# A change to a kernel

A Trainium2 kernel in Tile for eight cores. Each change is traced through the code before it is run; then its result is given, and at the end why.

## The inputs

From the reference program:

~~~python
kernel_name = 'mk_seq_postln_d1_jaxref_r8_bfee4a'
_drawn_inputs = setup_float32
def setup_float32(seed: int=0):
    np.random.seed(seed)
    _w = jnp.asarray
    def _L0_attn_setup():
        import jax, jax.numpy as jnp
        import numpy as np
        B, L, D, H = (2, 256, 128, 16)
        C = D // H
        SCALE = 1.0 / np.sqrt(D).astype(np.float32)
        key = jax.random.key(0)
        ks = jax.random.split(key, 5)
        return {'x': jax.random.normal(ks[0], (B, L, D), dtype=jnp.float32), 'w_qkv': jax.random.normal(ks[1], (3 * D, D), dtype=jnp.float32) * (1.0 / np.sqrt(D)), 'b_qkv': jax.random.normal(ks[2], (3 * D,), dtype=jnp.float32) * 0.02, 'w_o': jax.random.normal(ks[3], (D, D), dtype=jnp.float32) * (1.0 / np.sqrt(D)), 'b_o': jax.random.normal(ks[4], (D,), dtype=jnp.float32) * 0.02}
    _L0_attn_in = _L0_attn_setup()
    def _L0_ffn_setup():
        import jax, jax.numpy as jnp
        import numpy as np
        NUM_EXPERTS = 8
        N_EMBD = 128
        D_FF = 4 * N_EMBD
        B, S = (4, 256)
        key = jax.random.key(0)
        ks = jax.random.split(key, 6)
        x = jax.random.normal(ks[0], (B, S, N_EMBD), dtype=jnp.float32)
        gate_w = jax.random.normal(ks[1], (N_EMBD, NUM_EXPERTS), dtype=jnp.float32) * 0.02
        w1 = jax.random.normal(ks[2], (NUM_EXPERTS, N_EMBD, D_FF), dtype=jnp.float32) * 0.02
        b1 = jnp.zeros((NUM_EXPERTS, D_FF), dtype=jnp.float32)
        w2 = jax.random.normal(ks[3], (NUM_EXPERTS, D_FF, N_EMBD), dtype=jnp.float32) * 0.02
        b2 = jnp.zeros((NUM_EXPERTS, N_EMBD), dtype=jnp.float32)
        return {'x': x, 'gate_w': gate_w, 'w1': w1, 'b1': b1, 'w2': w2, 'b2': b2}
    _L0_ffn_in = _L0_ffn_setup()
    _d = {'L0_attn_x': _L0_attn_in['x'], 'L0_attn_w_qkv': _L0_attn_in['w_qkv'], 'L0_attn_b_qkv': _L0_attn_in['b_qkv'], 'L0_attn_w_o': _L0_attn_in['w_o'], 'L0_attn_b_o': _L0_attn_in['b_o'], 'L0_ffn_gate_w': _L0_ffn_in['gate_w'], 'L0_ffn_w1': _L0_ffn_in['w1'], 'L0_ffn_b1': _L0_ffn_in['b1'], 'L0_ffn_w2': _L0_ffn_in['w2'], 'L0_ffn_b2': _L0_ffn_in['b2']}
    _x0 = _d['L0_attn_x']
    _d['L0_attn_x'] = jax.random.normal(jax.random.fold_in(jax.random.key(0), 1), (8, 512, 128), dtype=_x0.dtype)
    del _x0
    return _d
def setup_float32(seed=0):
    import zlib
    import numpy as np
    out = dict(_drawn_inputs(seed))
    spreads = {'L0_ffn_b1': (0.0, 0.8), 'L0_ffn_b2': (0.0, 0.477)}
    factors = {'L0_attn_b_qkv': 4.89,
     'L0_attn_b_o': 5.421,
     'L0_ffn_gate_w': 3.068,
     'L0_ffn_w1': 6.179,
     'L0_ffn_w2': 5.617}
    for name, (base, spread) in spreads.items():
        noise = np.random.default_rng([zlib.crc32(name.encode()), seed]).standard_normal(out[name].shape)
        drawn = base * np.exp(spread * noise) if base else spread * noise
        out[name] = jnp.asarray(drawn.astype(out[name].dtype))
    for name, factor in factors.items():
        out[name] = (out[name] * factor).astype(out[name].dtype)
    return out
def setup_inputs():
    return {k: jnp.asarray(v).astype(jnp.bfloat16) for k, v in setup_float32(0).items()}
~~~

## The kernel

This version passes the check below. Parts that the changes do not touch are left out, as marked.

~~~python
import numpy as np
import concourse.bass as bass
import concourse.tile as tile
from concourse import mybir
from concourse.libnrt import get_dma_mask_from_physical, PhysicalAddress, ArmIdentity
BF = mybir.dt.bfloat16
F16 = mybir.dt.float16
F32 = mybir.dt.float32
I32 = mybir.dt.int32
U32 = mybir.dt.uint32
AF = mybir.ActivationFunctionType
OP = mybir.AluOpType
AX = mybir.AxisListType
ET = mybir.EngineType
SCALE = float(1.0 / np.sqrt(128.0))
EPS = 1e-5
CAP = 96
NS = 3
SAFE = 36.0
def input_shard_spec():
    return {"L0_attn_x": (("core_a", "core_b", "hbm"), None, None)}
def phys_of(arm, logical):
    for k in range(128):
        a = ArmIdentity(arm.node_id_4 * 128 + k, n=512 if arm.node_id_4 else 128)
        if a.logical == logical:
            return k
    raise AssertionError
def kernel(tc, ins, outs):
    nc = tc.nc
    out = outs[0]
    x = ins["L0_attn_x"]
    wqkv, bqkv = ins["L0_attn_w_qkv"], ins["L0_attn_b_qkv"]
    wo, bo = ins["L0_attn_w_o"], ins["L0_attn_b_o"]
    gw, w1, b1, w2, b2 = (ins["L0_ffn_" + k] for k in ("gate_w", "w1", "b1", "w2", "b2"))
    ar = np.arange(128)
    cf = np.zeros((128, 3 * 128 + 4 + 8 + 8), np.float32)
    cf[:, 0:128] = np.eye(128)
    cf[:, 128:256] = ar[:, None] < ar[None, :]
    cf[:, 256:384] = (ar[:, None] // 8) == (ar[None, :] // 8)
    for i in range(4):
        cf[:, 384 + i] = ((ar // 8) % 4 == i)
    for e in range(8):
        cf[:, 388 + e] = ar + CAP * e
        cf[0, 396 + e] = CAP * e
    cf_d = nc.inline_tensor(cf, name="constf")
    from contextlib import ExitStack
    with ExitStack() as st:
        P1 = st.enter_context(tc.tile_pool(name="p1", bufs=1))
# ... lines 49 to 56 stand in the diff
        x_sb = T([128, 4, 128], BF, "x_sb")
        nc.sync.dma_start(out=x_sb[:], in_=x[0].rearrange("(p t) d -> p t d", p=128))
        wq_sb = T([128, 3, 128], BF, "wq_sb")
        nc.scalar.dma_start(out=wq_sb[:], in_=wqkv[:, :].rearrange("(t p) d -> p t d", p=128))
        bq_sb = T([128, 3], BF, "bq_sb")
        nc.sync.dma_start(out=bq_sb[:], in_=bqkv[:].rearrange("(t p) -> p t", p=128))
        cst = T([128, 404], F32, "cst")
        nc.sync.dma_start(out=cst[:], in_=cf_d[:, :])
        wo_sb = T([128, 128], BF, "wo_sb")
        nc.sync.dma_start(out=wo_sb[:], in_=wo[:, :])
        gw_sb = T([128, 8], BF, "gw_sb")
        nc.sync.dma_start(out=gw_sb[:], in_=gw[:, :])
        w1_sb = T([128, 8, 512], BF, "w1_sb")
        nc.sync.dma_start(out=w1_sb[:], in_=w1[:, :, :].rearrange("e p f -> p e f"))
        bo_sb = T([128, 1], BF, "bo_sb")
        nc.sync.dma_start(out=bo_sb[:], in_=bo[:].rearrange("(e o) -> e o", o=1))
        b1r = T([128, 8, 512], BF, "b1r")
        w2_sb = T([128, 8, 4, 128], BF, "w2_sb")
# ... lines 75 to 118 stand in the diff
                nc.tensor.transpose(ps[:, n * 128:(n + 1) * 128], s, idb[:])
            copy(dst, ps[:, 0:128 * len(srcs)])
        xT = T([128, 512], BF, "xT")
        wT = T([128, 384], BF, "wT")
# ... lines 123 to 142 stand in the diff
                sl = slice(mc * 128, (mc + 1) * 128)
                nc.tensor.matmul(psv[:, sl], lhsT=xT[:, sl], rhs=wT[:, 256:384], start=True, stop=True)
            for i in range(4):
                src = psv[:].rearrange("p (m j c) -> p m j c", m=4, j=4)[:, :, :, 8 * i:8 * i + 8]
                dst = vz[:, i].rearrange("p m (j c) -> p m j c", j=4)[:, :, :, 8 * i:8 * i + 8]
                nc.vector.tensor_copy(dst, src)
                if i < 3:
                    nc.vector.tensor_scalar(kTm[:, i + 1, :], kT[:], cst[:, 385 + i:386 + i], None, op0=OP.mult)
        WG = T([128, 136], BF, "WG")
        WGl = T([128, 8], BF, "WGl")
        XG = T([128, 136], BF, "XG")
        brow = T([128, 136], BF, "brow")
        csn = T([128, 8], F32, "csn")
        trib = T([128, 128], BF, "trib")
# ... lines 157 to 179 stand in the diff
            nc.tensor.matmul(psg[:, 0:8], lhsT=wo_sb[:], rhs=gw_sb[:], start=True, stop=True)
            nc.tensor.matmul(psg[:, 8:16], lhsT=onesb[:], rhs=gw_sb[:], start=True, stop=True)
            nc.vector.tensor_copy(WG[:, 128:136], psg[:, 0:8])
            nc.vector.tensor_tensor(WGl[:], psg[:, 0:8], WG[:, 128:136], op=OP.subtract)
            nc.vector.tensor_scalar(csn[:], psg[:, 8:16], -1.0, None, op0=OP.mult)
        def derived_b():
            psb = psM.tile([1, 136], F32, name="ps_br", tag="m")
            kw = dict(skip_group_check=True)
            nc.tensor.matmul(psb[:, 0:128], lhsT=bo_sb[:], rhs=idb[:], start=True, stop=False, **kw)
            nc.tensor.matmul(psb[:, 128:136], lhsT=bo_sb[:], rhs=gw_sb[:], start=False, stop=False, **kw)
            nc.tensor.matmul(psb[:, 128:136], lhsT=bq_sb[:, 2:3], rhs=WGl[:], start=False, stop=False, **kw)
            nc.tensor.matmul(psb[:], lhsT=bq_sb[:, 2:3], rhs=WG[:], start=False, stop=True, **kw)
            nc.vector.tensor_copy(brow[0:1, :], psb[:])
            nc.vector.tensor_tensor(brow[32:33, :], psb[:], brow[0:1, :], op=OP.subtract)
        def guard(n):
            ps = psM.tile([128, 512], F32, name="ps_bd", tag="m")
            nc.tensor.matmul(ps[:], lhsT=blkb[:], rhs=sq[:, n, :], start=True, stop=True)
            nc.vector.tensor_reduce(mm[:, n:n + 1], ps[:], axis=AX.X, op=OP.max)
# ... lines 198 to 206 stand in the diff
            ps = psM.tile([128, 512], F32, name="ps_w1", tag="m")
            nc.tensor.matmul(ps[:], lhsT=nones[:], rhs=w1_sb[:, e, :], start=True, stop=False)
            nc.tensor.matmul(ps[:], lhsT=onr128[:], rhs=b1r[:, e, :], start=False, stop=True)
            return ps
# ... lines 211 to 220 stand in the diff
        def qk(u):
            c, i, jp = u // 8, (u // 2) % 4, u % 2
            S = psS.tile([128, 2, 512], F32, name="S")
            for mc in range(4):
                for hh in range(2):
                    r = slice(32 * (2 * jp + hh), 32 * (2 * jp + hh) + 32)
                    nc.tensor.matmul(S[:, hh, mc * 128:(mc + 1) * 128], lhsT=kTm[r, i, mc * 128:(mc + 1) * 128],
                                     rhs=qT[r, c * 128:(c + 1) * 128], start=True, stop=True,
                                     tile_position=(32 * (2 * jp + hh), 0))
            pt = PP.tile([128, 2, 512], BF, name="pt")
            nc.scalar.activation(pt[:], S[:], AF.Exp, scale=SCALE)
            return pt
        def av(nd, i, pts):
            kw = dict(skip_group_check=True)
            if i == 0:
                for j in range(4):
                    r = slice(32 * j, 32 * j + 32)
                    nc.tensor.matmul(nd[r, 0:256], lhsT=z32[:, 0:32], rhs=z32[:, 0:256], start=True, stop=False,
                                     tile_position=(0, 32 * j), **kw)
            for mc in range(4):
                for dn in range(2):
                    for j in range(4):
                        r = slice(32 * j, 32 * j + 32)
                        nc.tensor.matmul(nd[r, dn * 128:(dn + 1) * 128],
                                         lhsT=onz[:, i, :] if dn else vz[:, i, mc, r],
                                         rhs=pts[j // 2][:, j % 2, mc * 128:(mc + 1) * 128], start=False, stop=False,
                                         tile_position=(0, 32 * j), **kw)
            if i == 3:
                for j in range(4):
                    r = slice(32 * j, 32 * j + 32)
                    nc.tensor.matmul(nd[r, 0:256], lhsT=z32[:, 0:32], rhs=z32[:, 0:256], start=False, stop=True,
                                     tile_position=(0, 32 * j), **kw)
        def norm(t, nd, fast):
            rc = PW.tile([128, 128], F32, name="rc")
            if fast:
                lg = PW.tile([128, 128], F32, name="lg")
                nc.scalar.activation(lg[:], nd[:, 128:256], AF.Ln)
                nc.scalar.activation(rc[:], lg[:], AF.Exp, scale=-1.0)
            else:
                nc.vector.reciprocal(rc[:], nd[:, 128:256])
            nc.vector.tensor_tensor(headsT[:, t * 128:(t + 1) * 128], nd[:, 0:128], rc[:], op=OP.mult)
        def z_mm(t, xt=None, ht=None):
            sl = slice(t * 128, (t + 1) * 128)
            xt = xT[:, sl] if xt is None else xt
            ht = headsT[:, sl] if ht is None else ht
            pz = psM.tile([128, 136], F32, name="ps_z", tag="m")
            kw = dict(skip_group_check=True)
            nc.tensor.matmul(pz[:], lhsT=xt, rhs=XG[:], start=True, stop=False, **kw)
            nc.tensor.matmul(pz[:], lhsT=onr[:], rhs=brow[:], start=False, stop=False, **kw)
            nc.tensor.matmul(pz[:, 128:136], lhsT=ht, rhs=WGl[:], start=False, stop=False, **kw)
            nc.tensor.matmul(pz[:], lhsT=ht, rhs=WG[:], start=False, stop=True, **kw)
            return pz
        def ln_stats(src):
            bs = PW.tile([128, 6], F32, name="bs")
            nc.vector.bn_stats(bs[:], src)
            mv = PW.tile([128, 2], F32, name="mv")
            nc.vector.bn_aggr(mv[:], bs[:])
            ve = PW.tile([128, 1], F32, name="ve")
            nc.vector.tensor_scalar(ve[:], mv[:, 1:2], EPS, None, op0=OP.add)
            rs = PW.tile([128, 1], F32, name="rs")
            nc.gpsimd.tensor_tensor(rs[:], ve[:], mhalf[:], op=OP.pow)
            return mv, rs
        def onehot(t, pz, mv):
            L = PW.tile([128, 8], F32, name="L")
            nc.vector.scalar_tensor_tensor(L[:], csn[:], mv[:, 0:1], pz[:, 128:136], op0=OP.mult, op1=OP.add)
            mx = PW.tile([128, 8], F32, name="mx")
            nc.vector.max(mx[:], L[:])
            ix = PW.tile([128, 8], U32, name="ix")
# ... lines 289 to 291 left out
            nc.vector.tensor_scalar(oh[:, t, :], iota8[:], ixf[:], None, op0=OP.is_equal)
            return L, mx
        def x1_out(t, pz, mv, rs, which):
            dst = x1b if which == 0 else x1
            nc.vector.tensor_scalar(dst[:, t, :], pz[:, 0:128], mv[:, 0:1], rs[:], op0=OP.subtract, op1=OP.mult)
        def prob_pow(L, mx, rs):
            Ls = PW.tile([128, 8], F32, name="Ls")
            nc.vector.tensor_scalar(Ls[:], L[:], mx[:, 0:1], rs[:], op0=OP.subtract, op1=OP.mult)
            ex = PW.tile([128, 8], F32, name="ex")
            nc.gpsimd.tensor_tensor(ex[:], ebase[:], Ls[:], op=OP.pow)
            return ex
        def prob_sum(t, ex):
            sm = PW.tile([128, 1], F32, name="sm")
            nc.vector.reduce_sum(sm[:], ex[:], axis=AX.X)
            nc.vector.reciprocal(pw_[:, t:t + 1], sm[:])
        def post_dve(t, pz):
            mv, rs = ln_stats(pz[:, 0:128])
            L, mx = onehot(t, pz, mv)
            x1_out(t, pz, mv, rs, 0)
            x1_out(t, pz, mv, rs, 1)
            return prob_pow(L, mx, rs)
        def rank_mm(t):
            pk = psM.tile([128, 8], F32, name="ps_k", tag="m")
            nc.tensor.matmul(pk[:], lhsT=onr[:], rhs=baser[:], start=True, stop=False)
            for tt in range(t):
                nc.tensor.matmul(pk[:], lhsT=onesb[:], rhs=oh[:, tt, :], start=False, stop=False)
            nc.tensor.matmul(pk[:], lhsT=trib[:], rhs=oh[:, t, :], start=False, stop=True)
            return pk
        def rank_dve(t, pk):
            jk = PW.tile([128, 8], F32, name="jk")
            pos = PW.tile([128, 1], F32, name="pos")
            nc.vector.scalar_tensor_tensor(jk[:], pk[:], 1.0, oh[:, t, :], op0=OP.mult, op1=OP.mult, accum_out=pos[:])
            nc.vector.tensor_scalar(perm[:, t, :], iosl[:], pos[:], None, op0=OP.is_equal)
            dp = PW.tile([128, 128], F16, name="dp")
            nc.vector.tensor_scalar(dp[:], id16[:], pos[:], None, op0=OP.mult)
            return dp
        def pos_bc(t, dp):
            pp = psM.tile([128, 128], F32, name="ps_p", tag="m")
# ... lines 330 to 337 stand in the diff
        def gather_mm(h):
            ps = psM.tile([128, H], F32, name="ps_g", tag="m")
            for t in range(NS):
                nc.tensor.matmul(ps[:], lhsT=x1b[:, t, :], rhs=perm[:, t, h * H:(h + 1) * H],
                                 start=(t == 0), stop=(t == NS - 1))
            return ps
        def gather_ev(h, ps):
            nc.vector.tensor_scalar(xs[:, h * H:(h + 1) * H], ps[:], 1.0, None, op0=OP.add)
        def overflow():
# ... lines 347 to 357 stand in the diff
            for k in range(2):
                e = 2 * e2 + k
                for c in range(4):
                    nc.tensor.matmul(S[:, k, c * CAP:(c + 1) * CAP], lhsT=w1p[:, e, c * 128:(c + 1) * 128],
                                     rhs=xs[:, e * CAP:(e + 1) * CAP], start=True, stop=True)
            nc.scalar.activation(hs[:, 2 * e2:2 * e2 + 2].rearrange("p a b c -> p a (b c)"), S[:, :, 0:4 * CAP], AF.Gelu)
        ysb = T([128, 8, 128], BF, "ysb")
        def ffn2_sparse_mm(ps, h, ks):
            for k in ks:
                e = 4 * h + k
                for c in range(4):
                    nc.tensor.matmul(ps[0:CAP, k, :], lhsT=hs[:, e, c, :], rhs=w2_sb[:, e, c, :],
                                     start=(c == 0), stop=(c == 3))
        def ffn2_sparse_ev(ps, h):
            nc.vector.tensor_tensor(ysb[0:CAP, 4 * h:4 * h + 4, :], ps[0:CAP], b2bc[0:CAP, 4 * h:4 * h + 4, :], op=OP.add)
        def combine_mm(t):
            ps = psN.tile([128, 128], F32, name="ps_cb", tag="nd")
            for e in range(8):
                nc.tensor.matmul(ps[:], lhsT=permT[0:CAP, e, t * 128:(t + 1) * 128], rhs=ysb[0:CAP, e, :],
                                 start=(e == 0), stop=(e == 7))
            return ps
        def combine_acc(t, ps):
            a = PW.tile([128, 128], F32, name="acc_s")
            nc.vector.scalar_tensor_tensor(a[:], ps[:], pw_[:, t:t + 1], x1[:, t, :], op0=OP.mult, op1=OP.add)
            return a
        def final_out(dst, a, mv, rs):
            nc.vector.tensor_scalar(dst, a[:], mv[:, 0:1], rs[:], op0=OP.subtract, op1=OP.mult)
        x1T = T([128, 128], BF, "x1T")
        def x1_transpose(t):
            ps = psM.tile([128, 128], BF, name="ps_xt", tag="m")
            nc.tensor.transpose(ps[:], x1b[:, t, :], idb[:])
            nc.vector.tensor_scalar(x1T[:], ps[:], 1.0, None, op0=OP.add)
        def ffn1_dense(e2):
            S = psS.tile([128, 2, 512], F32, name="S")
            for k in range(2):
                e = e2 * 2 + k
                for c in range(4):
                    nc.tensor.matmul(S[:, k, c * 128:(c + 1) * 128], lhsT=w1p[:, e, c * 128:(c + 1) * 128],
                                     rhs=x1T[:], start=True, stop=True)
            h = PP.tile([128, 2, 512], BF, name="pt")
            nc.scalar.activation(h[:], S[:], AF.Gelu)
            return h
        def dense_init(t):
            G = PW.tile([128, 8], F32, name="G")
            nc.vector.tensor_scalar(G[:], oh[:, t, :], pw_[:, t:t + 1], None, op0=OP.mult)
            psg = psM.tile([8, 128], F32, name="ps_gt", tag="m")
            nc.tensor.transpose(psg[:], G[:], cst[:, 0:128])
            GT = PW.tile([8, 128], BF, name="GT")
            nc.vector.tensor_copy(GT[:], psg[:])
            psb = psM.tile([128, 128], F32, name="ps_b", tag="m")
            nc.tensor.matmul(psb[:], lhsT=GT[:], rhs=b2_sb[:], start=True, stop=True)
# ... lines 409 to 431 stand in the diff
                    d0 = 32 * j + 8 * i
                    S = psS.tile([128, 2, 512], F32, name="S")
                    nc.tensor.matmul(S[:, 0, :], lhsT=qf[r, :], rhs=kTm[r, i, :], start=True, stop=True,
                                     tile_position=(32 * j, 0))
                    m = PW.tile([128, 1], F32, name="em")
                    nc.vector.reduce_max(m[:], S[:, 0, :], axis=AX.X)
                    nm = PW.tile([128, 1], F32, name="enm")
                    nc.vector.tensor_scalar(nm[:], m[:], -SCALE, None, op0=OP.mult)
                    pe = PP.tile([128, 2, 512], BF, name="pt")
                    dn = PW.tile([128, 1], F32, name="edn")
                    nc.scalar.activation(pe[:, 0, :], S[:, 0, :], AF.Exp, bias=nm[:], scale=SCALE, accum_out=dn[:])
                    rd = PW.tile([128, 1], F32, name="erd")
                    nc.vector.reciprocal(rd[:], dn[:])
                    nc.vector.tensor_scalar(pe[:, 0, :], pe[:, 0, :], rd[:], None, op0=OP.mult)
                    pst = psM.tile([128, 512], BF, name="ps_et", tag="m")
                    for mc in range(4):
                        nc.tensor.transpose(pst[:, mc * 128:(mc + 1) * 128], pe[:, 0, mc * 128:(mc + 1) * 128], idb[:])
                    nc.vector.tensor_copy(pe[:, 1, :], pst[:])
                    for mc in range(4):
                        nc.tensor.matmul(ph[:, d0:d0 + 8], lhsT=pe[:, 1, mc * 128:(mc + 1) * 128],
                                         rhs=vz[:, i, mc, d0:d0 + 8], start=(mc == 0), stop=(mc == 3))
            hb = PW.tile([128, 128], BF, name="hb")
# ... lines 454 to 500 stand in the diff
                    dp[c] = rank_dve(c, pk)
                if c >= 0 and i == 2:
                    pos_bc(c, dp[c])
# ... lines 504 to 573 stand in the diff
~~~

## The check

Each version is built for the chip and then run in the instruction-level simulator with its race detector on. The run must end, and the outputs must be finite and agree with the reference within bounds. A version can fail by a data race, a semaphore race, a deadlock, NaN or inf, wrong values, a read of memory that it has not written, or a refusal by the build. The simulator fills memory that was never written with NaN and refuses most reads of bytes that still belong to an earlier tile. Tile gives a tile its slot at its first write; tiles of one tag take their slots in the order in which the code first writes them, while other ready work may be reordered; a deadlock over slots is found when the kernel is built.

## Change 1, to the kernel above

~~~diff
--- before.py
+++ after.py
@@ -49,8 +49,8 @@
         PW = st.enter_context(tc.tile_pool(name="pw", bufs=3))
         PP = st.enter_context(tc.tile_pool(name="pp", bufs=6))
         psS = st.enter_context(tc.tile_pool(name="psS", bufs=2, space=bass.MemoryType.PSUM))
-        psN = st.enter_context(tc.tile_pool(name="psN", bufs=2, space=bass.MemoryType.PSUM))
-        psM = st.enter_context(tc.tile_pool(name="psM", bufs=2, space=bass.MemoryType.PSUM))
+        psN = st.enter_context(tc.tile_pool(name="psN", bufs=1, space=bass.MemoryType.PSUM))
+        psM = st.enter_context(tc.tile_pool(name="psM", bufs=3, space=bass.MemoryType.PSUM))
         nc.scalar.preload_act_table_set("natural_log_exp_and_others")
         def T(shape, dt, name):
             return P1.tile(shape, dt, name=name)
@@ -75,44 +75,22 @@
         b2_sb = T([8, 128], BF, "b2_sb")
         b2bc = T([128, 8, 128], BF, "b2bc")
         iof = T([128, 128], F32, "iof")
-        nc.gpsimd.iota(iof[:], pattern=[[1, 128]], base=0, channel_multiplier=-1, allow_small_or_imprecise_dtypes=True)
         idb = T([128, 128], BF, "idb")
         z32 = T([128, 512], BF, "z32")
-        nc.vector.memset(z32[:], 0.0)
-        nc.vector.tensor_scalar(idb[:], iof[:], 0.0, None, op0=OP.is_equal)
         onz = T([128, 4, 32], BF, "onz")
-        nc.vector.memset(onz[:], 0.0)
-        for i in range(4):
-            nc.vector.memset(onz[:, i, 8 * i:8 * i + 8], 1.0)
         vz = T([128, 4, 4, 128], BF, "vz")
-        nc.gpsimd.memset(vz[:].rearrange("p a b c -> p (a b c)").bitcast(U32), 0)
-        nc.gpsimd.memset(b1r[:].rearrange("p a b -> p (a b)").bitcast(U32), 0)
-        nc.sync.dma_start(out=b1r[0:1], in_=b1[:, :].rearrange("(o e) f -> o e f", o=1))
-        nc.sync.dma_start(out=w2_sb[:], in_=w2[:, :, :].rearrange("e (c p) d -> p e c d", p=128))
-        nc.sync.dma_start(out=b2_sb[:], in_=b2[:, :])
-        nc.sync.dma_start(out=b2bc[:], in_=b2[:, :].rearrange("(o e) d -> o e d", o=1).broadcast_to([128, 8, 128]))
         nones = T([128, 128], BF, "nones")
-        nc.vector.memset(nones[:], -1.0 / 128)
         onr128 = T([128, 128], BF, "onr128")
-        nc.vector.memset(onr128[:], 0.0)
-        nc.vector.memset(onr128[0:1, :], 1.0 / 128)
         mhalf = T([128, 1], F32, "mhalf")
-        nc.vector.memset(mhalf[:], -0.5)
         ebase = T([128, 8], F32, "ebase")
-        nc.vector.memset(ebase[:], float(np.e))
         onesb = T([128, 128], BF, "onesb")
-        nc.vector.memset(onesb[:], 1.0)
         ones16 = T([128, 128], F16, "ones16")
-        nc.vector.memset(ones16[:], 1.0)
         onr = T([128, 128], BF, "onr")
-        nc.vector.memset(onr[:], 0.0)
-        nc.vector.memset(onr[0:1, :], 1.0)
-        nc.vector.memset(onr[32:33, :], 1.0)
         iota8 = T([128, 8], F32, "iota8")
-        nc.gpsimd.iota(iota8[:], pattern=[[1, 8]], base=0, channel_multiplier=0, allow_small_or_imprecise_dtypes=True)
         iosl = T([128, 8 * CAP], F16, "iosl")
-        nc.gpsimd.iota(iosl[:], pattern=[[1, 8 * CAP]], base=0, channel_multiplier=0, allow_small_or_imprecise_dtypes=True)
-        land = T([128, 8, 4, 128], BF, "land")
+        landA = T([128, 8, NS, 128], BF, "landA")
+        landB = T([128, 8, 128], BF, "landB")
+        bqf = T([128, 3], F32, "bqf")
         def transp(dst, srcs, copy):
             ps = psM.tile([128, 512], BF, name="ps_t", tag="m")
             for n, s in enumerate(srcs):
@@ -123,20 +101,46 @@
         qT = T([128, 512], BF, "qT")
         kT = T([128, 512], BF, "kT")
         kTm = T([128, 4, 512], BF, "kTm")
-        bqf = T([128, 3], F32, "bqf")
         def proj(k):
             ps = psM.tile([128, 512], F32, name="ps_q", tag="m")
             nc.tensor.matmul(ps[:], lhsT=wT[:, k * 128:(k + 1) * 128], rhs=xT[:], start=True, stop=True)
             return ps
-        with tc.manual_schedule(engines={ET.Activation, ET.PE, ET.DVE}):
-            nc.vector.tensor_copy(bqf[:], bq_sb[:])
+        with tc.manual_schedule(engines={ET.Activation, ET.PE, ET.DVE, ET.Pool}):
+            nc.gpsimd.iota(iof[:], pattern=[[1, 128]], base=0, channel_multiplier=-1, allow_small_or_imprecise_dtypes=True)
+            nc.vector.memset(z32[:], 0.0)
+            nc.vector.tensor_scalar(idb[:], iof[:], 0.0, None, op0=OP.is_equal)
+            warm = psS.tile([128, 2, 512], F32, name="S")
+            for k in range(8):
+                nc.tensor.matmul(warm[:, k % 2, :], lhsT=z32[:, 0:128], rhs=z32[:], start=True, stop=True)
+            nc.gpsimd.memset(vz[:].rearrange("p a b c -> p (a b c)").bitcast(U32), 0)
+            nc.gpsimd.tensor_copy(bqf[:], bq_sb[:])
+            nc.vector.memset(onz[:], 0.0)
+            for i in range(4):
+                nc.vector.memset(onz[:, i, 8 * i:8 * i + 8], 1.0)
+            nc.vector.memset(nones[:], -1.0 / 128)
+            nc.vector.memset(onr128[:], 0.0)
+            nc.vector.memset(onr128[0:1, :], 1.0 / 128)
+            nc.vector.memset(mhalf[:], -0.5)
+            nc.vector.memset(ebase[:], float(np.e))
+            nc.vector.memset(onesb[:], 1.0)
+            nc.vector.memset(ones16[:], 1.0)
+            nc.vector.memset(onr[:], 0.0)
+            nc.vector.memset(onr[0:1, :], 1.0)
+            nc.vector.memset(onr[32:33, :], 1.0)
             transp(xT[:], [x_sb[:, t, :] for t in range(4)], nc.vector.tensor_copy)
-            transp(wT[:], [wq_sb[:, t, :] for t in range(3)], nc.scalar.copy)
+            transp(wT[:, 128:256], [wq_sb[:, 1, :]], nc.scalar.copy)
+            transp(wT[:, 0:128], [wq_sb[:, 0, :]], nc.scalar.copy)
             psk = proj(1)
             psq = proj(0)
+            nc.vector.tensor_scalar(kTm[:, 0, :], psk[:], bqf[:, 1:2], cst[:, 384:385], op0=OP.add, op1=OP.mult)
             nc.scalar.activation(qT[:], psq[:], AF.Identity, bias=bqf[:, 0:1])
             nc.scalar.activation(kT[:], psk[:], AF.Identity, bias=bqf[:, 1:2])
-            nc.vector.tensor_scalar(kTm[:, 0, :], psk[:], bqf[:, 1:2], cst[:, 384:385], op0=OP.add, op1=OP.mult)
+            transp(wT[:, 256:384], [wq_sb[:, 2, :]], nc.vector.tensor_copy)
+            nc.gpsimd.memset(b1r[:].rearrange("p a b -> p (a b)").bitcast(U32), 0)
+        nc.sync.dma_start(out=w2_sb[:], in_=w2[:, :, :].rearrange("e (c p) d -> p e c d", p=128))
+        nc.sync.dma_start(out=b2_sb[:], in_=b2[:, :])
+        nc.sync.dma_start(out=b2bc[:], in_=b2[:, :].rearrange("(o e) d -> o e d", o=1).broadcast_to([128, 8, 128]))
+        nc.sync.dma_start(out=b1r[0:1], in_=b1[:, :].rearrange("(o e) f -> o e f", o=1))
         def v_proj():
             psv = psM.tile([128, 512], F32, name="ps_v", tag="m")
             for mc in range(4):
@@ -157,23 +161,29 @@
         blkb = T([128, 128], BF, "blkb")
         id16 = T([128, 128], F16, "id16")
         baser = T([128, 8], BF, "baser")
-        flag = T([1, 1], I32, "flag")
-        fb = T([1, 1], F32, "fb")
+        flag = T([128, 1], I32, "flag")
+        fmask = T([128, 64], U32, "fmask")
+        yoX = T([128, 4, 128], BF, "yoX")
+        fb = T([128, 1], F32, "fb")
         w1p = T([128, 8, 512], BF, "w1p")
         sq = T([128, 2, 512], BF, "sq")
         mm = T([128, 2], F32, "mm")
-        bd = T([128, 1], BF, "bd")
+        bd = T([128, 1], F32, "bd")
         def pool_consts():
+            nc.gpsimd.tensor_copy(blkb[:], cst[:, 256:384])
+            nc.gpsimd.tensor_tensor(sq[:, 0, :], qT[:], qT[:], op=OP.mult)
+            nc.gpsimd.tensor_tensor(sq[:, 1, :], kT[:], kT[:], op=OP.mult)
+            nc.gpsimd.memset(brow[:], 0.0)
             nc.gpsimd.tensor_scalar(XG[:, 0:128], cst[:, 0:128], 2.0, None, op0=OP.mult)
             nc.gpsimd.tensor_scalar(XG[:, 128:136], gw_sb[:], 2.0, None, op0=OP.mult)
-            nc.gpsimd.memset(brow[:], 0.0)
+            nc.gpsimd.iota(iota8[:], pattern=[[1, 8]], base=0, channel_multiplier=0, allow_small_or_imprecise_dtypes=True)
+            nc.gpsimd.iota(iosl[:], pattern=[[1, 8 * CAP]], base=0, channel_multiplier=0, allow_small_or_imprecise_dtypes=True)
             nc.gpsimd.tensor_copy(trib[:], cst[:, 128:256])
             nc.gpsimd.tensor_copy(baser[:], cst[:, 396:404])
             nc.gpsimd.tensor_copy(id16[:], cst[:, 0:128])
-            nc.gpsimd.tensor_copy(blkb[:], cst[:, 256:384])
-            nc.gpsimd.tensor_tensor(sq[:, 0, :], qT[:], qT[:], op=OP.mult)
-            nc.gpsimd.tensor_tensor(sq[:, 1, :], kT[:], kT[:], op=OP.mult)
-            nc.gpsimd.memset(land[:].rearrange("p a b c -> p (a b c)").bitcast(U32), 0)
+            nc.gpsimd.memset(landA[:].rearrange("p a b c -> p (a b c)").bitcast(U32), 0)
+            nc.gpsimd.memset(yoX[:].rearrange("p a b -> p (a b)").bitcast(U32), 0)
+            nc.gpsimd.memset(landB[:].rearrange("p a b -> p (a b)").bitcast(U32), 0)
         def derived_a():
             transp(WG[:, 0:128], [wo_sb[:]], nc.vector.tensor_copy)
             psg = psM.tile([128, 16], F32, name="ps_wg", tag="m")
@@ -198,9 +208,11 @@
             if n == 1:
                 nc.vector.tensor_tensor(bd[:], mm[:, 0:1], mm[:, 1:2], op=OP.mult)
         def guard_flag():
-            ps2 = psM.tile([1, 128], F32, name="ps_bd2", tag="m")
-            nc.tensor.matmul(ps2[:], lhsT=bd[:], rhs=idb[:], start=True, stop=True)
-            bm = T([1, 1], F32, "bm")
+            db = T([128, 128], BF, "db")
+            nc.vector.tensor_scalar(db[:], idb[:], bd[:], None, op0=OP.mult)
+            ps2 = psM.tile([128, 128], F32, name="ps_bd2", tag="m")
+            nc.tensor.matmul(ps2[:], lhsT=onesb[:], rhs=db[:], start=True, stop=True)
+            bm = T([128, 1], F32, "bm")
             nc.vector.tensor_reduce(bm[:], ps2[:], axis=AX.X, op=OP.max)
             nc.vector.tensor_scalar(fb[:], bm[:], (SAFE / SCALE) ** 2, None, op0=OP.is_gt)
         def fold_mm(e):
@@ -211,10 +223,10 @@
         def fold_add(e, ps):
             nc.vector.tensor_tensor(w1p[:, e, :], ps[:], w1_sb[:, e, :], op=OP.add)
         headsT = T([128, 512], BF, "headsT")
-        x1 = T([128, 4, 128], F32, "x1")
-        x1b = T([128, 4, 128], BF, "x1b")
-        pw_ = T([128, 4], F32, "pw_")
-        oh = T([128, 4, 8], BF, "oh")
+        x1 = T([128, 5, 128], F32, "x1")
+        x1b = T([128, 5, 128], BF, "x1b")
+        pw_ = T([128, 5], F32, "pw_")
+        oh = T([128, 5, 8], BF, "oh")
         yo = T([128, 4, 128], BF, "yo")
         perm = T([128, NS, 8 * CAP], BF, "perm")
         posT = T([128, NS * 128], F16, "posT")
@@ -330,8 +342,9 @@
             nc.tensor.matmul(pp[:], lhsT=ones16[:], rhs=dp[:], start=True, stop=True)
             sl = slice(t * 128, (t + 1) * 128)
             nc.vector.tensor_copy(posT[:, sl], pp[:])
-            for e in range(8):
-                nc.gpsimd.tensor_scalar(permT[0:CAP, e, sl], posT[0:CAP, sl], cst[0:CAP, 388 + e:389 + e], None, op0=OP.is_equal)
+        def build_permT(es):
+            for e in es:
+                nc.vector.tensor_scalar(permT[0:CAP, e, :], posT[0:CAP, :], cst[0:CAP, 388 + e:389 + e], None, op0=OP.is_equal)
         xs = T([128, 8 * CAP], BF, "xs")
         permT = T([128, 8, NS * 128], BF, "permT")
         H = 4 * CAP
@@ -347,11 +360,12 @@
             ps = psM.tile([128, 8], F32, name="ps_c", tag="m")
             for t in range(NS):
                 nc.tensor.matmul(ps[:], lhsT=onesb[:], rhs=oh[:, t, :], start=(t == 0), stop=(t == NS - 1))
-            cm = T([1, 1], F32, "cm")
-            nc.vector.tensor_reduce(cm[:], ps[0:1, :], axis=AX.X, op=OP.max)
-            f2 = T([1, 1], F32, "f2")
-            nc.vector.tensor_scalar(f2[:], cm[:], float(CAP), fb[:], op0=OP.is_gt, op1=OP.max)
-            nc.vector.tensor_copy(flag[:], f2[:])
+            cm = T([128, 1], F32, "cm")
+            nc.vector.tensor_reduce(cm[:], ps[:], axis=AX.X, op=OP.max)
+            nc.vector.tensor_scalar(flag[:], cm[:], float(CAP), fb[:], op0=OP.is_gt, op1=OP.max)
+            nc.vector.tensor_copy(fmask[:], flag[:].broadcast_to([128, 64]))
+        def pick(t):
+            nc.vector.copy_predicated(yo[:, t, :].bitcast(U32), fmask[:], yoX[:, t, :].bitcast(U32))
         hs = T([128, 8, 4, CAP], BF, "hs")
         def ffn1_sparse(e2):
             S = psS.tile([128, 2, 512], F32, name="S")
@@ -409,23 +423,25 @@
             acc = PW.tile([128, 128], F32, name="acc")
             nc.vector.tensor_tensor(acc[:], psb[:], x1[:, t, :], op=OP.add)
             return G, acc
-        def ffn2_dense_mm(e, h):
-            psy = psM.tile([128, 128], F32, name="ps_y", tag="m")
-            for c in range(4):
-                nc.tensor.matmul(psy[:], lhsT=h[:, e % 2, c * 128:(c + 1) * 128], rhs=w2_sb[:, e, c, :],
-                                 start=(c == 0), stop=(c == 3))
+        def ffn2_dense_mm(e2, h):
+            psy = psM.tile([128, 2, 128], F32, name="ps_y", tag="m")
+            for k in range(2):
+                for c in range(4):
+                    nc.tensor.matmul(psy[:, k, :], lhsT=h[:, k, c * 128:(c + 1) * 128], rhs=w2_sb[:, 2 * e2 + k, c, :],
+                                     start=(c == 0), stop=(c == 3))
             return psy
-        def ffn2_dense_acc(e, psy, G, acc):
-            nc.vector.scalar_tensor_tensor(acc[:], psy[:], G[:, e:e + 1], acc[:], op0=OP.mult, op1=OP.add)
+        def ffn2_dense_acc(e2, psy, G, acc):
+            for k in range(2):
+                e = 2 * e2 + k
+                nc.vector.scalar_tensor_tensor(acc[:], psy[:, k, :], G[:, e:e + 1], acc[:], op0=OP.mult, op1=OP.add)
         def ffn2_dense(e2, h, G, acc):
-            for e in (2 * e2, 2 * e2 + 1):
-                ffn2_dense_acc(e, ffn2_dense_mm(e, h), G, acc)
+            ffn2_dense_acc(e2, ffn2_dense_mm(e2, h), G, acc)
         def exact_tile(t):
             qf = T([128, 128], BF, "qf")
             nc.vector.tensor_copy(qf[:], qT[:, bass.ds(t * 128, 128)])
             xf = T([128, 128], BF, "xf")
             nc.vector.tensor_copy(xf[:], xT[:, bass.ds(t * 128, 128)])
-            ph = psN.tile([128, 128], F32, name="ps_h", tag="nd")
+            ph = psM.tile([128, 128], F32, name="ps_h", tag="m")
             for j in range(4):
                 for i in range(4):
                     r = slice(32 * j, 32 * j + 32)
@@ -454,47 +470,68 @@
             nc.vector.tensor_copy(hb[:], ph[:])
             hf = T([128, 128], BF, "hf")
             transp(hf[:], [hb[:]], nc.vector.tensor_copy)
-            prob_sum(3, post_dve(3, z_mm(3, xf[:], hf[:])))
-            x1_transpose(3)
-            G, acc = dense_init(3)
+            prob_sum(4, post_dve(4, z_mm(4, xf[:], hf[:])))
+            x1_transpose(4)
+            G, acc = dense_init(4)
             for e2 in range(4):
                 ffn2_dense(e2, ffn1_dense(e2), G, acc)
             yt = T([128, 128], BF, "yt")
             final_out(yt[:], acc, *ln_stats(acc[:]))
-            nc.vector.tensor_copy(yo[:, bass.ds(t, 1), :].rearrange("p o d -> p (o d)"), yt[:])
+            nc.vector.tensor_copy(yoX[:, bass.ds(t, 1), :].rearrange("p o d -> p (o d)"), yt[:])
         def exact_all():
             with tc.For_i(0, 4, 1) as t:
                 exact_tile(t)
-        with tc.manual_schedule(engines={ET.Activation, ET.PE, ET.DVE}):
+        cc_cm = tc.collective(replica_groups=[list(range(8))], shared_outs=[landA[:], landB[:]], sems=2)
+        def send(cc, land, src, sem, first):
+            for arm in tc.SwitchCoreId([ET.Pool], n=128):
+                rank = arm.logical % 8
+                base = arm.logical - rank
+                root = phys_of(arm, base)
+                if rank != 0:
+                    pa = PhysicalAddress.from_phys(root)
+                    cc.remote_dma(land[:, rank], src, remote_sem=sem, pid=pa.pnc, routing_id=pa.rid,
+                                  dma_engine_mask=get_dma_mask_from_physical(int(arm) % 128, root))
+                else:
+                    if first:
+                        cc.wait_entry_barrier(synchronizes=[landA[:], landB[:]])
+                    inc = 0
+                    for r in range(1, 8):
+                        inc += bin(get_dma_mask_from_physical(phys_of(arm, base + r), int(arm) % 128)).count("1")
+                    cc.wait_inc(sem, inc, acquire=[land[:]])
+        with tc.manual_schedule(engines={ET.Activation, ET.PE, ET.DVE, ET.Pool}):
             pts = {0: qk(0), 1: qk(1)}
+            pool_consts()
+            cc = cc_cm.__enter__()
             v_proj()
-            pool_consts()
             nds, ex, dp = {}, {}, {}
-            def attn_slot(P):
-                c, i = P // 4, P % 4
+            def attn_qk(P):
                 for u in (2 * P + 2, 2 * P + 3):
                     if u < 32:
                         pts[u] = qk(u)
+            def attn_av(P):
+                c, i = P // 4, P % 4
                 if i == 0:
                     nds[c] = psN.tile([128, 512], F32, name="nd", tag="nd")
                 av(nds[c], i, (pts.pop(2 * P), pts.pop(2 * P + 1)))
+            folds = {2: 0, 3: 1, 5: 2, 6: 3, 7: 4, 9: 5, 10: 6, 11: 7}
+            for P in range(15):
+                attn_qk(P)
+                attn_av(P)
+                c, i = P // 4 - 1, P % 4
                 if i == 3:
-                    norm(c, nds[c], c == 3)
-            folds = {1: 0, 2: 1, 3: 2, 5: 3, 6: 4, 7: 5, 10: 6, 11: 7}
-            for P in range(15):
-                attn_slot(P)
-                c, i = P // 4 - 1, P % 4
-                fp = None
+                    norm(P // 4, nds[P // 4], False)
                 if P == 0:
                     derived_a()
                 if P == 1:
                     derived_b()
-                if P in (8, 9):
-                    guard(P - 8)
-                if P == 12:
+                    guard(0)
+                if P == 2:
+                    guard(1)
+                if P == 3:
                     guard_flag()
                 if c >= 0 and i == 0:
                     ex[c] = post_dve(c, z_mm(c))
+                fp = None
                 if c >= 0 and i == 1:
                     pk = rank_mm(c)
                     fp = fold_mm(folds[P]) if P in folds else None
@@ -504,70 +541,65 @@
                     prob_sum(c, ex[c])
                 if P in folds:
                     fold_add(folds[P], fp or fold_mm(folds[P]))
-            g0 = gather_mm(0)
-            gather_ev(0, g0)
-            overflow()
-            attn_slot(15)
-            g1 = gather_mm(1)
+                if P == 14:
+                    overflow()
+                    gather_ev(0, gather_mm(0))
+            attn_av(15)
+            rv = nc.values_load(flag[0:1, 0:1], min_val=0, max_val=1, skip_runtime_bounds_check_because="0 or 1 by is_gt")
+            with tc.If(rv > 0):
+                exact_all()
+            norm(3, nds[3], True)
             pz = z_mm(3)
-            gather_ev(1, g1)
+            build_permT(range(0, 2))
             ffn1_sparse(0)
             ffn1_sparse(1)
             mv, rs = ln_stats(pz[:, 0:128])
             L, mx = onehot(3, pz, mv)
+            g1 = gather_mm(1)
             x1_out(3, pz, mv, rs, 0)
             x1_transpose(3)
+            gather_ev(1, g1)
             x1_out(3, pz, mv, rs, 1)
             ex3 = prob_pow(L, mx, rs)
             ffn1_sparse(2)
             ffn1_sparse(3)
-            ys = [psN.tile([128, 4, 128], F32, name="ps_ys", tag="nd") for _ in range(1)]
-            ffn2_sparse_mm(ys[0], 0, (0, 1))
+            build_permT(range(2, 8))
+            ys0 = psM.tile([128, 4, 128], F32, name="ps_ys", tag="m")
+            ffn2_sparse_mm(ys0, 0, (0, 1))
             hd = [ffn1_dense(0)]
             prob_sum(3, ex3)
+            hd.append(ffn1_dense(1))
+            ffn2_sparse_mm(ys0, 0, (2, 3))
+            ffn2_sparse_ev(ys0, 0)
             G3, acc3 = dense_init(3)
-            hd.append(ffn1_dense(1))
-            ffn2_sparse_mm(ys[0], 0, (2, 3))
-            ffn2_sparse_ev(ys[0], 0)
             hd.append(ffn1_dense(2))
+            ys1 = psM.tile([128, 4, 128], F32, name="ps_ys", tag="m")
+            ffn2_sparse_mm(ys1, 1, (0, 1))
+            hd.append(ffn1_dense(3))
+            ffn2_sparse_mm(ys1, 1, (2, 3))
+            ffn2_sparse_ev(ys1, 1)
             ffn2_dense(0, hd[0], G3, acc3)
-            hd.append(ffn1_dense(3))
-            ys.append(psN.tile([128, 4, 128], F32, name="ps_ys", tag="nd"))
-            ffn2_sparse_mm(ys[1], 1, (0, 1, 2, 3))
-            ffn2_sparse_ev(ys[1], 1)
+            a0 = combine_acc(0, combine_mm(0))
+            f0 = ln_stats(a0[:])
             ffn2_dense(1, hd[1], G3, acc3)
-            cb = combine_mm(0)
-            a0 = combine_acc(0, cb)
-            ffn2_dense(2, hd[2], G3, acc3)
-            f0 = ln_stats(a0[:])
             a1 = combine_acc(1, combine_mm(1))
             f1 = ln_stats(a1[:])
             final_out(yo[:, 0, :], a0, *f0)
+            ffn2_dense(2, hd[2], G3, acc3)
             a2 = combine_acc(2, combine_mm(2))
             f2 = ln_stats(a2[:])
             final_out(yo[:, 1, :], a1, *f1)
             ffn2_dense(3, hd[3], G3, acc3)
             f3 = ln_stats(acc3[:])
             final_out(yo[:, 2, :], a2, *f2)
+            for t in range(NS):
+                pick(t)
+            send(cc, landA, yo[:, 0:NS, :], cc.sems[0], True)
             final_out(yo[:, 3, :], acc3, *f3)
-        rv = nc.values_load(flag[0:1, 0:1], min_val=0, max_val=1)
-        with tc.If(rv > 0):
-            exact_all()
-        with tc.collective(replica_groups=[list(range(8))], shared_outs=[land[:]], sems=1) as cc:
-            (recv,) = cc.sems
-            for arm in tc.SwitchCoreId([ET.Pool], n=128):
-                rank = arm.logical % 8
-                base = arm.logical - rank
-                root = phys_of(arm, base)
-                if rank != 0:
-                    pa = PhysicalAddress.from_phys(root)
-                    cc.remote_dma(land[:, rank], yo[:], remote_sem=recv, pid=pa.pnc, routing_id=pa.rid,
-                                  dma_engine_mask=get_dma_mask_from_physical(int(arm) % 128, root))
-                else:
-                    cc.wait_entry_barrier(synchronizes=[land[:]])
-                    inc = 0
-                    for r in range(1, 8):
-                        inc += bin(get_dma_mask_from_physical(phys_of(arm, base + r), int(arm) % 128)).count("1")
-                    cc.wait_inc(recv, inc, acquire=[land[:]])
-        nc.sync.dma_start(out=out[0].rearrange("(p t) d -> p t d", p=128), in_=yo[:])
-        nc.sync.dma_start(out=out[1:8].rearrange("r (p t) d -> p r t d", p=128), in_=land[:, 1:8])
+            pick(3)
+            send(cc, landB, yo[:, 3, :], cc.sems[1], False)
+            cc_cm.__exit__(None, None, None)
+        ov = out[:, :, :].rearrange("r (p t) d -> p r t d", p=128)
+        nc.sync.dma_start(out=ov[:, 0], in_=yo[:])
+        nc.sync.dma_start(out=ov[:, 1:8, 0:NS], in_=landA[:, 1:8])
+        nc.scalar.dma_start(out=ov[:, 1:8, NS], in_=landB[:, 1:8])
~~~

### Trace

1. Hunks in diff order.
- Pools: psN goes from 2 slots to 1 and psM from 2 to 3.
- Setup: memsets, iotas and late loads move. `land` splits into `landA` [128,8,3,128] and `landB` [128,8,128].
- First manual block: Pool joins. Warm matmuls are added on tag S, `bqf` is copied on Pool, and wT is transposed in three pieces.
- Constants: `flag`, `fb`, `bd` change shape or dtype. `fmask` and `yoX` are new, and `pool_consts` is reordered.
- `guard_flag`: a diagonal `db` with a ones matmul.
- `x1`, `x1b`, `pw_`, `oh` gain index 4.
- permT is built on Vector by `build_permT`.
- `overflow` writes `flag` directly and fills `fmask`; `pick` is new.
- Dense FFN pairs experts in `psy` [128,2,128]. `exact_tile` uses index 4, `yoX`, and psM for `ph`.
- Main schedule: collective opened early, `If` before `norm(3)`, two sends, three output DMAs.

2. PSUM space. S is [128,2,512] F32, 4096 bytes, two banks, so psS takes 4. psN takes 1 and psM 3. The sum is 8 of 8 banks.

3. Can the single nd slot lock up? `nds[0]` is first written by `attn_av(0)`. At P=3, `norm(P//4, nds[P // 4], False)` reads it, and this precedes `attn_av(4)` in the code. P=7 and P=11 repeat this for c=1 and 2. `nds[3]` starts at P=12 and is read by `norm(3, nds[3], True)`, before the first `combine_mm`. Inside the `If`, `ph` is now in psM, so nothing there asks for the slot while `nds[3]` lives. Each combine tile is read by its `combine_acc` before the next is written, and Vector's order matches TensorE's. No cycle.

4. psM in the opening. xT's ps_t takes slot A, wT[128:256] B, wT[0:128] C. `psk` takes A after the xT copy; `psq` takes B after Scalar's first copy. The last ps_t needs C, released by Scalar's second copy, which precedes the two Identity activations. `ps_v` then needs A, after kTm (Vector) and kT (Scalar) read `psk`. Every release precedes its waiter.

5. Opening operands. `warm` is written from `z32` alone, after its memset, and is never read; the two qk tiles take the next S slots. `idb` follows the Pool iota. `bqf` reads `bq_sb` after its DMA and is written before kTm. The two pointer scalars `bqf[:, 1:2]` and `cst[:, 384:385]` are both F32, meeting the Vector rule of one scalar dtype. The `b1r` memset comes before its row DMA in the code, so Tile orders them. `v_proj` finds wT[256:384] written by the last transp.

6. Are the Pool constants there before their readers? `blkb` and `sq` precede `guard(0)` at P=1. `brow` is zeroed before `derived_b` writes rows 0 and 32. `iota8`, `XG`, `trib`, `baser`, `id16`, `iosl` serve readers from P=4 on. All are dependencies Tile tracks, and no Pool instruction before them waits on those readers.

7. Guard arithmetic. `db[k,n]` = bd[k] where k=n, else 0. Ones transposed times `db` gives bd[n] in every row, and the max over X is the same maximum on 128 partitions. `bd` is rounded to bf16 in `db` where it used to be rounded in `bd`. `fb` is [128,1] F32, legal as a pointer scalar.

8. Loop trips.
- P=0: qk(2) and qk(3) with i=1 read `kTm[:, 1]`, written in `v_proj`; then `derived_a`.
- P=5: c=0, i=1, rank tile, then fold 2 because `folds[5]` is 2.
- P=14: c=2, i=2. `pos_bc(2)` writes the last third of posT, then `overflow` and gather half 0 read oh[0..2] and perm[0..2], set by P=12 and P=13.
Folds cover 0 to 7 exactly, ending at P=11. The last qk are u=30 and 31 at P=14, and `attn_av(15)` pops both.

9. Flag and mask. `is_gt` yields 0 or 1, max with `fb` keeps 0 or 1, and the Int32 write is exact. `fmask` is [128,64] U32, matching `yo[:, t, :].bitcast(U32)`, where 128 bf16 make 64 words. `yoX` is zeroed on Pool, so an untaken `If` leaves defined bytes. All three SBUF operands start at partition 0, so the different-quadrant hang has no opening.

10. Does the moved `If` clobber the normal path? `exact_tile` writes index 4 of `x1`, `x1b`, `pw_`, `oh`, plus `yoX` and `x1T`. `x1T` is rewritten by `x1_transpose(3)` afterwards. headsT and `yo` are untouched. Its inputs w1p, XG and brow are finished by P=11. No psM tile has a pending reader when it starts. Whether the builder takes a loop inside an open collective in a manual block is not shown in the printed lines.

11. Tail slots. `pz`, `ps_g` and `ps_xt` fill psM. Vector runs x1_out(0), the x1T add, `gather_ev(1)`, x1_out(1). `ys0` needs `pz`'s slot, released by x1_out(1). TensorE before it runs ffn1_sparse(2) and (3), which need `gather_ev(1)`, itself needing only `ps_g`. Then ps_gt, ps_b, ys1 and the psy tiles each follow a read already emitted. Four `pt` tiles from the dense FFN fit in six slots.

12. Values in the tail. ffn1_sparse(0) and (1) use experts 0 to 3, xs half 0. Half 1 is written before (2). permT experts 0,1 then 2..7 are built before `combine_mm`, with all 384 columns of posT present. In `psy`, group k=0 finishes its four matmuls before k=1's start clears the bank's bits; the Trainium skill's PSUM page says the clear leaves data alone, so the finished sum survives. At most two mv/rs pairs overlap in three slots, as with f0 and f1.

13. Sends. Both lands are zeroed before `cc_cm.__enter__()`, which names both as shared outputs. Shapes: `landA[:, rank]` against `yo[:, 0:NS, :]` is [128,3,128]; `landB[:, rank]` against `yo[:, 3, :]` is [128,128]. Picks 0..2 precede the first send, and pick(3) the second. `final_out(yo[:, 3, :], ...)` writes bytes disjoint from the first send's source. The two sends use separate semaphores, which avoids the shared-count hazard the Trainium skill's DMA page warns of. The root's first Pool wait holds no pow that is still needed, as f3's pow is earlier. The second send's root skips the entry wait, which its own Pool queue already passed.

14. Outputs. `ov[:, 0]` takes [128,4,128]; `ov[:, 1:8, 0:NS]` takes [128,7,3,128]; `ov[:, 1:8, NS]` takes [128,7,128]. They cover every row once, from written bytes, after the acquires.

15. SBUF growth is small: the two lands equal the old one, and `yoX`, `db`, `fmask` and index 4 add under 3 KiB.

16. Weighing: no fault followed from any step. The riskiest new access is the second remote write into `landB`, closed by its memset before the collective's entry and by `cc.wait_inc(sem, inc, acquire=[land[:]])` on its own semaphore. The remaining doubt is the builder's handling of the `If` inside the open collective. A pass is expected.

Verdict before the run: it passes the check (chance of passing: 75 in 100).

### Result

The version passed the check.

## Why change 1 passed

A near version deadlocked:

~~~text
concourse.bass_interp.DeadlockException: Deadlock detected!
Tile ps_h_1414 (needed by I-1397, BassTileConditionalBlock from kernel.py::548) is waiting for a slot of tag 'nd' of pool 'psN' (bufs=1); all of that tag's slots are held by nd_1151.
If the tiles on a line above must be live at the same time, raise bufs= for their tag or give some of them another tag.
Core 0, ins I-1918, InstActivation from kernel.py::268 deadlocked waiting for instruction I-1397, BassTileConditionalBlock from kernel.py::548 to start in instruction I-1918
[cut]
~~~

From that version to this one:

~~~diff
--- before.py
+++ after.py
@@ -183,4 +183,5 @@
             nc.gpsimd.tensor_copy(id16[:], cst[:, 0:128])
             nc.gpsimd.memset(landA[:].rearrange("p a b c -> p (a b c)").bitcast(U32), 0)
+            nc.gpsimd.memset(yoX[:].rearrange("p a b -> p (a b)").bitcast(U32), 0)
             nc.gpsimd.memset(landB[:].rearrange("p a b -> p (a b)").bitcast(U32), 0)
         def derived_a():
@@ -441,5 +442,5 @@
             xf = T([128, 128], BF, "xf")
             nc.vector.tensor_copy(xf[:], xT[:, bass.ds(t * 128, 128)])
-            ph = psN.tile([128, 128], F32, name="ps_h", tag="nd")
+            ph = psM.tile([128, 128], F32, name="ps_h", tag="m")
             for j in range(4):
                 for i in range(4):
~~~

The place most easily broken is the exact path inside `tc.If(rv > 0)`. The change cuts psN to `bufs=1` and moves the `If` ahead of `norm(3, nds[3], True)`. When the block starts, `nds[3]` has been written by `attn_av(12)` to `attn_av(15)` but not read, so it holds the only `nd` slot.

The line that keeps this right is `ph = psM.tile([128, 128], F32, name="ps_h", tag="m")`. With it nothing in the block asks for `nd`. On psM, `ph` leaves two of three slots to turn over for the other tiles. The other line that differs, the memset of `yoX`, takes no PSUM slot and so has no part in this deadlock.

The near version had `ph = psN.tile([128, 128], F32, name="ps_h", tag="nd")`. Its message names `ps_h_1414`, needed by the conditional block I-1397, waiting on `nd_1151`. The block is scheduled as one unit, so it cannot start. I-1918, an InstActivation, waits for it; counted through the printed code, line 268 of the near version is the `AF.Ln` read of `nd` in `norm`, placed later in the manual schedule. The slot is freed only after the last read of `nds[3]`, the Vector multiply that ends `norm` and needs the result of that activation.

The rule, from the message: a tag with one slot cannot serve a tile whose need precedes the holder's last read where that read must stay behind the need, so that both tiles must be live at the same time, as here with the block in the manual schedule. In the kernel before the change, psN had `bufs=2` and the `If` stood after every `nd` tile had been consumed.

On a chip. No chip run of this version is shown, and a pass in the simulator leaves that open.

The trace in hindsight. The forecast was right. Step 3 decided it: the `If` precedes the last read of `nds[3]`, and `ph` is in psM.

Step 11, "`ys0` needs `pz`'s slot", is false: slots come from a free pool, and on Vector the reads of `ps_xt` and `ps_g` end before `x1_out(1)`, so `ys0` need not wait for `pz`. Step 4, "`ps_v` then needs A", is false in the same way: the slot of `psq` is released by the qT activation, which Scalar runs before the kT activation that reads `psk`.

Step 13, "The root's first Pool wait", is false for `cc.wait_inc`: in its default form it executes nothing and holds no engine; later accesses to the acquired land wait.

Step 10 left the builder's handling of the `If` inside the open collective as a doubt; the pass settles that it builds. It did not count psM inside `exact_tile`. Whether the arm was taken is not shown.

To carry over. When a change cuts a tag to one slot and moves a conditional block earlier, check every tile of that tag first written inside the block against a tile written before it and read only after it.
